# A change to a kernel

A Trainium2 kernel in Tile for eight cores. Each change is traced through the code before it is run; then its result is given, and at the end why.

## The inputs

From the reference program:

~~~python
kernel_name = 'mk_prb_d1_jaxref_r4_65530d'
_drawn_inputs = setup_float32
def setup_float32(seed: int=0):
    np.random.seed(seed)
    _w = jnp.asarray
    def _L0_attn_setup():
        import jax, jax.numpy as jnp
        import numpy as np
        B, S, D_MODEL, N_HEADS = (2, 512, 512, 16)
        HEAD_DIM = D_MODEL // N_HEADS
        ROPE_BASE = 10000.0
        def _rope_cos_sin(seq_len, head_dim, dtype):
            inv_freq = 1.0 / ROPE_BASE ** (jnp.arange(0, head_dim, 2, dtype=jnp.float32) / head_dim)
            t = jnp.arange(seq_len, dtype=jnp.float32)
            freqs = jnp.outer(t, inv_freq)
            emb = jnp.concatenate([freqs, freqs], axis=-1)
            return (jnp.cos(emb).astype(dtype), jnp.sin(emb).astype(dtype))
        def _rotate_half(x):
            half = x.shape[-1] // 2
            return jnp.concatenate([-x[..., half:], x[..., :half]], axis=-1)
        def _apply_rope(q, k):
            cos, sin = _rope_cos_sin(q.shape[2], q.shape[3], q.dtype)
            cos = cos[None, None]
            sin = sin[None, None]
            q = q * cos + _rotate_half(q) * sin
            k = k * cos + _rotate_half(k) * sin
            return (q, k)
        key = jax.random.key(0)
        kx, kq, kk, kv, ko = jax.random.split(key, 5)
        s = 1.0 / np.sqrt(D_MODEL)
        return {'x': jax.random.normal(kx, (B, S, D_MODEL), dtype=jnp.float32), 'Wq': jax.random.normal(kq, (D_MODEL, D_MODEL), dtype=jnp.float32) * s, 'Wk': jax.random.normal(kk, (D_MODEL, D_MODEL), dtype=jnp.float32) * s, 'Wv': jax.random.normal(kv, (D_MODEL, D_MODEL), dtype=jnp.float32) * s, 'Wo': jax.random.normal(ko, (D_MODEL, D_MODEL), dtype=jnp.float32) * s}
    _L0_attn_in = _L0_attn_setup()
    def _L0_ffn_setup():
        import jax, jax.numpy as jnp
        import numpy as np
        NUM_EXPERTS_PER_TOK = 2
        key = jax.random.key(0)
        k1, k2, k3, k4 = jax.random.split(key, 4)
        B, S, D, O, E = (4, 512, 512, 512, 8)
        x = jax.random.normal(k1, (B, S, D), dtype=jnp.float32)
        gate_w = jax.random.normal(k2, (E, D), dtype=jnp.float32) * (1.0 / np.sqrt(D))
        expert_w = jax.random.normal(k3, (E, O, D), dtype=jnp.float32) * (1.0 / np.sqrt(D))
        expert_b = jax.random.normal(k4, (E, O), dtype=jnp.float32) * 0.01
        return {'x': x, 'gate_w': gate_w, 'expert_w': expert_w, 'expert_b': expert_b}
    _L0_ffn_in = _L0_ffn_setup()
    _d = {'L0_attn_x': _L0_attn_in['x'], 'L0_attn_Wq': _L0_attn_in['Wq'], 'L0_attn_Wk': _L0_attn_in['Wk'], 'L0_attn_Wv': _L0_attn_in['Wv'], 'L0_attn_Wo': _L0_attn_in['Wo'], 'L0_ffn_gate_w': _L0_ffn_in['gate_w'], 'L0_ffn_expert_w': _L0_ffn_in['expert_w'], 'L0_ffn_expert_b': _L0_ffn_in['expert_b']}
    _x0 = _d['L0_attn_x']
    _d['L0_attn_x'] = jax.random.normal(jax.random.fold_in(jax.random.key(0), 1), (8, 512, 512), dtype=_x0.dtype)
    del _x0
    return _d
def setup_float32(seed=0):
    import zlib
    import numpy as np
    out = dict(_drawn_inputs(seed))
    spreads = {}
    factors = {'L0_ffn_expert_b': 8.0}
    for name, (base, spread) in spreads.items():
        noise = np.random.default_rng([zlib.crc32(name.encode()), seed]).standard_normal(out[name].shape)
        drawn = base * np.exp(spread * noise) if base else spread * noise
        out[name] = jnp.asarray(drawn.astype(out[name].dtype))
    for name, factor in factors.items():
        out[name] = (out[name] * factor).astype(out[name].dtype)
    return out
def setup_inputs():
    return {k: jnp.asarray(v).astype(jnp.bfloat16) for k, v in setup_float32(0).items()}
~~~

## The kernel

This version passes the check below.

~~~python
import numpy as np
from concourse import bass, mybir
from concourse.libnrt import (
    PhysicalAddress,
    get_dma_mask_from_physical,
    logical_to_physical_core_id,
)
DT = mybir.dt
BF = DT.bfloat16
FH = DT.float16
F32 = DT.float32
I32 = DT.int32
U16 = DT.uint16
AF = mybir.ActivationFunctionType
ALU = mybir.AluOpType
ET = mybir.EngineType
AX = mybir.AxisListType
S, D, H, HD, E = 512, 512, 16, 32, 8
C = 64
NT = S // 128
def input_shard_spec():
    return {"L0_attn_x": (("core_a", "core_b", "hbm"), None, None)}
def _rope_tables():
    import ml_dtypes
    inv = 1.0 / 10000.0 ** (np.arange(0, HD, 2, dtype=np.float32) / HD)
    fr = np.outer(np.arange(S, dtype=np.float32), inv)
    emb = np.concatenate([fr, fr], axis=-1).T
    t = np.concatenate([np.tile(np.cos(emb), (4, 1)), np.tile(np.sin(emb), (4, 1))], axis=1)
    return t.astype(ml_dtypes.bfloat16)
def _mats():
    import ml_dtypes
    perm = np.zeros((128, 128), np.float32)
    for q in range(4):
        for o in range(32):
            if o < 16:
                perm[32 * q + o + 16, 32 * q + o] = -1.0
            else:
                perm[32 * q + o - 16, 32 * q + o] = 1.0
    before = np.triu(np.ones((128, 128), np.float32), 1)
    ones = np.ones((128, 128), np.float32)
    return np.concatenate([perm, before, ones], axis=1).astype(ml_dtypes.bfloat16)
def _consts():
    import ml_dtypes
    io8 = np.tile(np.arange(E, dtype=np.float32), (128, 1))
    io64 = np.tile(np.arange(1, C + 1, dtype=np.float32), (128, 1))
    t = np.concatenate([_rope_tables().astype(np.float32), io8, io64], axis=1)
    return t.astype(ml_dtypes.bfloat16)
def _sel():
    import ml_dtypes
    return np.repeat(np.eye(E, dtype=np.float32), 128, axis=1).astype(ml_dtypes.bfloat16)
def kernel(tc, ins, outs):
    nc = tc.nc
    x_d = ins["L0_attn_x"]
    out = outs[0]
    v, sc, g, pe = nc.vector, nc.scalar, nc.gpsimd, nc.tensor
    d_mats = nc.inline_tensor(_mats())
    d_cst = nc.inline_tensor(_consts())
    d_sel = nc.inline_tensor(_sel())
    keys_np = np.concatenate([np.tile(np.arange(S), (128, 1)), np.arange(128)[:, None] + 128 * np.arange(NT)[None, :]], axis=1)
    d_keys = nc.inline_tensor(keys_np.astype(np.float32))
    scale = 1.0 / float(np.sqrt(np.float32(HD)))
    with (
        tc.sbuf_pool(name="sb", bufs=1) as sb,
        tc.sbuf_pool(name="wk", bufs=2) as wk,
        tc.sbuf_pool(name="pTp", bufs=5) as pTp,
        tc.sbuf_pool(name="sw", bufs=1) as sw,
        tc.sbuf_pool(name="rq", bufs=4) as rq,
        tc.sbuf_pool(name="rp", bufs=5) as rp,
        tc.psum_pool(name="pss", bufs=2) as pss,
        tc.psum_pool(name="psm", bufs=2) as psm,
        tc.psum_pool(name="pso", bufs=2) as pso,
    ):
        every = sb.tile([128, E, NT, D], BF, name="every")
        x = sb.tile([128, NT, D], BF, name="x")
        xr = x_d[0].rearrange("(t p) d -> p t d", p=128)
        mats = sb.tile([128, 384], BF, name="mats")
        cst = sb.tile([128, 2 * S + E + C], BF, name="cst")
        sel = sb.tile([8, E, 128], BF, name="sel")
        gw = sb.tile([8, D], BF, name="gw")
        eb = sb.tile([8, D], BF, name="eb")
        wT = {}
        xT = sb.tile([128, 4, S], BF, name="xT")
        def load(k, src):
            wT[k] = sb.tile([128, 4, 512], BF, name="w" + str(k))
            nc.sync.dma_start_transpose(out=wT[k][:], in_=src)
        sc.preload_act_table_set("natural_log_exp_and_others")
        nc.sync.dma_start(out=x[:, 0:1], in_=xr[:, 0:1])
        nc.scalar.dma_start(out=x[:, 1:2], in_=xr[:, 1:2])
        nc.sync.dma_start(out=x[:, 2:3], in_=xr[:, 2:3])
        nc.scalar.dma_start(out=x[:, 3:4], in_=xr[:, 3:4])
        nc.scalar.dma_start(out=mats[:], in_=d_mats[:, :])
        load("Wq", ins["L0_attn_Wq"][:, :])
        load("Wk", ins["L0_attn_Wk"][:, :])
        nc.sync.dma_start(out=cst[:], in_=d_cst[:, :])
        nc.sync.dma_start(out=gw[:], in_=ins["L0_ffn_gate_w"][:, :])
        nc.sync.dma_start_transpose(out=xT[:], in_=x_d[0])
        load("Wv", ins["L0_attn_Wv"][:, :])
        nc.sync.dma_start(out=eb[:], in_=ins["L0_ffn_expert_b"][:, :])
        nc.sync.dma_start(out=sel[:].rearrange("p e m -> p (e m)"), in_=d_sel[:, :])
        for e in range(E):
            load(e, ins["L0_ffn_expert_w"][e])
            if e == 4:
                load("Wo", ins["L0_attn_Wo"][:, :])
        cos, sin = cst[:, 0:512], cst[:, 512:1024]
        io8 = cst[:, 2 * S : 2 * S + E]
        io64 = cst[:, 2 * S + E :]
        perm, before, ones = (mats[:, 128 * k : 128 * k + 128] for k in range(3))
        warm = sb.tile([128, 512], BF, name="warm")
        v.memset(warm[:].bitcast(F32), 0.0)
        pw = pso.tile([128, S], F32, name="pw", tag="o")
        for k in range(8):
            pe.matmul(pw[:], lhsT=warm[:, 0:128], rhs=warm[:], start=True, stop=True)
        ident = sb.tile([128, 128], BF, name="ident")
        idn = ident[:]
        g.memset(idn, 1.0)
        g.affine_select(
            out=idn, in_=idn, pattern=[[-1, 128]], compare_op=ALU.is_equal, fill=0.0, base=0, channel_multiplier=1
        )
        for t in range(NT):
            g.memset(every[:, 1:, t].bitcast(F32), 0.0)
        eps = sb.tile([128, 1], F32, name="eps")
        v.memset(eps[:], 1e-5)
        onef = sb.tile([128, 128], F32, name="onef")
        g.memset(onef[:], 1.0)
        xnT = sb.tile([128, 4, S], BF, name="xnT")
        xn = sb.tile([128, NT, D], BF, name="xn")
        st = sb.tile([128, NT, 6], F32, name="st")
        mv = sb.tile([128, NT, 2], F32, name="mv")
        rs = sb.tile([128, NT], F32, name="rs")
        nm = sb.tile([128, NT], F32, name="nm")
        def stats(t):
            v.bn_stats(st[:, t, :], x[:, t, :])
            v.bn_aggr(mv[:, t, :], st[:, t, :])
            sc.activation(rs[:, t : t + 1], mv[:, t, 1:2], AF.Ln, bias=eps[:])
            sc.activation(rs[:, t : t + 1], rs[:, t : t + 1], AF.Exp, scale=-0.5)
        def normalise(t):
            v.tensor_scalar(xn[:, t, :], x[:, t, :], mv[:, t, 0:1], rs[:, t : t + 1], op0=ALU.subtract, op1=ALU.mult)
            tp = psm.tile([128, 4, 128], BF, name="tp", tag="m")
            for d in range(4):
                pe.transpose(tp[:, d, :], xn[:, t, d * 128 : d * 128 + 128], idn)
            sc.activation(xnT[:, :, t * 128 : t * 128 + 128], tp[:], AF.Copy)
        gT = sb.tile([128, 4, 8], BF, name="gT")
        shp = [128, NT, E]
        L = sb.tile([128, NT, E], F32, name="L")
        top = sb.tile([128, NT, 8], F32, name="top")
        ti = sb.tile([128, NT, 8], U16, name="ti")
        w12 = sb.tile([128, 2, NT], F32, name="w12")
        e2 = sb.tile([128, NT], F32, name="e2")
        gs = sb.tile([128, E], F32, name="gs")
        wg = sb.tile([128, NT, E], BF, name="wg")
        oh = sb.tile([128, 2, NT, E], F32, name="oh")
        wgT = sb.tile([8, S], BF, name="wgT")
        mk = sb.tile([128, NT, E], BF, name="mk")
        slot = sb.tile([128, NT, E], F32, name="slot")
        one = [sb.tile([128, E, C], BF, name="one%d" % i) for i in range(NT)]
        onew = [sb.tile([128, E, C], BF, name="onew%d" % i) for i in range(NT)]
        Xs = [sb.tile([128, 4, E, 2 * C], BF, name="Xs%d" % p) for p in range(2)]
        ys = [sb.tile([128, E, D], BF, name="ys%d" % p) for p in range(2)]
        bk = [sb.tile([128, E, 128], BF, name="bk%d" % p) for p in range(2)]
        def gate_weights():
            tg = psm.tile([128, 4, 8], BF, name="tg", tag="m")
            for d in range(4):
                pe.transpose(tg[:, d, :], gw[:, d * 128 : d * 128 + 128], idn[0:8, 0:8])
            v.tensor_copy(gT[:], tg[:])
        def gate():
            pl = psm.tile([128, NT + 1, E], F32, name="pl", tag="m")
            for d in range(4):
                pe.matmul(pl[:, NT, :], lhsT=ones, rhs=gT[:, d, :], start=d == 0, stop=d == 3)
            for t in range(NT):
                for d in range(4):
                    pe.matmul(pl[:, t, :], lhsT=xT[:, d, t * 128 : t * 128 + 128], rhs=gT[:, d, :], start=d == 0, stop=d == 3)
            v.tensor_copy(gs[:], pl[:, NT, :])
            v.tensor_tensor(L[:], gs[:, None, :].to_broadcast(shp), nm[:, :, None].to_broadcast(shp), op=ALU.mult)
            v.tensor_tensor(L[:], L[:], pl[:, 0:NT, :], op=ALU.add)
            for t in range(NT):
                v.max(top[:, t, :], L[:, t, :])
            for t in range(NT):
                v.max_index(ti[:, t, :], top[:, t, :], L[:, t, :])
            for k in range(2):
                v.tensor_tensor(oh[:, k], io8[:, None, :].to_broadcast(shp), ti[:, :, k : k + 1].to_broadcast(shp), op=ALU.is_equal)
            v.tensor_tensor(mk[:], oh[:, 0], oh[:, 1], op=ALU.add)
        def place():
            pp = psm.tile([128, NT, E], F32, name="pp", tag="m")
            pe.matmul(pp[:].rearrange("p t e -> p (t e)"), lhsT=before, rhs=mk[:].rearrange("p t e -> p (t e)"), start=True, stop=True)
            v.scalar_tensor_tensor(slot[:], pp[:], 1.0, mk[:], op0=ALU.add, op1=ALU.mult)
        sh = [128, E, C]
        def mark(i):
            v.tensor_tensor(
                one[i][:],
                io64[:, None, :].to_broadcast(sh),
                slot[:, i, :, None].to_broadcast(sh),
                op=ALU.is_equal,
            )
        def differ():
            v.tensor_tensor(e2[:], top[:, :, 1], top[:, :, 0], op=ALU.subtract)
            v.tensor_tensor(e2[:], e2[:], rs[:], op=ALU.mult)
        def weigh():
            sc.activation(e2[:], e2[:], AF.Exp)
            v.tensor_scalar(w12[:, 0], e2[:], 1.0, None, op0=ALU.add)
            v.reciprocal(w12[:, 0], w12[:, 0])
            v.tensor_tensor(w12[:, 1], e2[:], w12[:, 0], op=ALU.mult)
            for k in range(2):
                v.tensor_tensor(oh[:, k], oh[:, k], w12[:, k, :, None].to_broadcast(shp), op=ALU.mult)
            v.tensor_tensor(wg[:], oh[:, 0], oh[:, 1], op=ALU.add)
        def weigh_marks(i):
            g.tensor_tensor(onew[i][:], one[i][:], wg[:, i, :, None].to_broadcast(sh), op=ALU.mult)
        def dispatch(i):
            p, h = i // 2, i % 2
            for dd in range(2):
                pd = pss.tile([128, 2, E * C], F32, name="pd", tag="s")
                for k in range(2):
                    d = 2 * dd + k
                    pe.matmul(
                        pd[:, k, :],
                        lhsT=xn[:, i, d * 128 : d * 128 + 128],
                        rhs=one[i][:].rearrange("p e c -> p (e c)"),
                        start=True,
                        stop=True,
                    )
                src = pd[:].rearrange("p k (e c) -> p k e c", e=E)
                dst = Xs[p][:, 2 * dd : 2 * dd + 2, :, h * C : h * C + C]
                if dd == 0 or i < 2:
                    sc.activation(dst, src, AF.Copy)
                else:
                    v.tensor_copy(dst, src)
        def expert(p, e):
            py = pso.tile([128, D], F32, name="py", tag="o")
            for d in range(4):
                pe.matmul(py[:], lhsT=Xs[p][:, d, e, :], rhs=wT[e][:, d, :], start=d == 0, stop=d == 3)
            if e % 2 == 0:
                sc.activation(ys[p][:, e, :], py[:], AF.Copy)
            else:
                v.tensor_copy(ys[p][:, e, :], py[:])
        def back(p):
            pb = psm.tile([128, E, 128], BF, name="pb", tag="m")
            for e in range(E):
                for h in range(2):
                    pe.transpose(pb[h * C : h * C + C, e, :], onew[2 * p + h][:, e, :], idn, tile_position=(0, h * C))
            sc.activation(bk[p][:], pb[:], AF.Copy)
        def gate_transposed():
            tw = psm.tile([8, S], BF, name="tw", tag="m")
            for t in range(NT):
                pe.transpose(tw[:, t * 128 : t * 128 + 128], wg[:, t, :], idn)
            v.tensor_copy(wgT[:], tw[:])
        qk = sb.tile([128, 4, 2, S], BF, name="qk")
        t12 = {}
        pqs = {}
        def rotations(z, oo):
            for b in range(2):
                pq = pqs[z, oo]
                qs = rq.tile([128, S], BF, name="qs")
                sc.activation(qs[:], pq[b], AF.Copy)
                t1 = rp.tile([128, S], BF, name="t1")
                t2 = rp.tile([128, S], BF, name="t2")
                v.tensor_tensor(t2[:], qs[:], sin, op=ALU.mult)
                g.tensor_tensor(t1[:], qs[:], cos, op=ALU.mult)
                t12[z, 2 * oo + b] = t1, t2
        def q_product():
            for oo in range(2):
                pq = pss.tile([128, 2, S], F32, name="pq", tag="s")
                pqs[0, oo] = [pq[:, 0], pq[:, 1]]
            stats(0)
            stats(1)
            normalise(0)
            for t in range(NT):
                if t + 2 < NT:
                    stats(t + 2)
                if t + 1 < NT:
                    normalise(t + 1)
                ts = slice(t * 128, t * 128 + 128)
                for o in range(4):
                    for d in range(4):
                        pe.matmul(
                            pqs[0, o // 2][o % 2][:, ts],
                            lhsT=wT["Wq"][:, d, o * 128 : o * 128 + 128],
                            rhs=xnT[:, d, ts],
                            start=d == 0,
                            stop=d == 3,
                        )
            v.tensor_scalar(nm[:], mv[:, :, 0], -1.0, None, op0=ALU.mult)
        def k_product(oo):
            if oo:
                pq = pss.tile([128, 2, S], F32, name="pq", tag="s")
                pq = [pq[:, 0], pq[:, 1]]
            else:
                pq = [pso.tile([128, S], F32, name="pq", tag="o")[:] for _ in range(2)]
            for b in range(2):
                for d in range(4):
                    c0 = (2 * oo + b) * 128
                    pe.matmul(pq[b], lhsT=wT["Wk"][:, d, c0 : c0 + 128], rhs=xnT[:, d, :], start=d == 0, stop=d == 3)
            pqs[1, oo] = pq
        def rotate(z, o):
            t1, t2 = t12[z, o]
            pr = pso.tile([128, S], F32, name="pr", tag="o")
            pe.matmul(pr[:], lhsT=perm, rhs=t2[:], start=True, stop=True)
            v.tensor_tensor(qk[:, o, z], pr[:], t1[:], op=ALU.add)
        V = sb.tile([128, NT, H, HD + 1], BF, name="V")
        g.memset(V[:, :, :, HD : HD + 1], 1.0)
        def values(t):
            pv = psm.tile([128, D], F32, name="pv", tag="m")
            for d in range(4):
                pe.matmul(pv[:], lhsT=xnT[:, d, t * 128 : t * 128 + 128], rhs=wT["Wv"][:, d, :], start=d == 0, stop=d == 3)
            sc.activation(V[:, t, :, 0:HD], pv[:].rearrange("p (h d) -> p h d", d=HD), AF.Copy)
        mine = sb.tile([128, NT, D], BF, name="mine")
        sums = sb.tile([128, NT, H], F32, name="sums")
        aTs = sb.tile([128, NT, 4, 128], BF, name="aTs")
        ds = bass.ds
        def transposed(i, at):
            tpa = psm.tile([128, 4, 128], BF, name="tpa", tag="m")
            atf = at[:].rearrange("p h d -> p (h d)")
            for d in range(4):
                pe.transpose(tpa[:, d, :], atf[:, d * 128 : d * 128 + 128], idn)
            v.tensor_copy(aTs[:, ds(i, 1)], tpa[:, None])
        ats, avs, pTs = {}, {}, {}
        def scores(i, q):
            n = (i + 1) * 128
            ps = [pss.tile([128, 2, 512], F32, name="ps", tag="s") for _ in range(2)]
            for j in range(i + 1):
                for r in range(4):
                    p0 = 32 * r
                    pe.matmul(
                        ps[r // 2][:, r % 2, j * 128 : j * 128 + 128],
                        lhsT=qk[p0 : p0 + 32, q, 1, j * 128 : j * 128 + 128],
                        rhs=qk[p0 : p0 + 32, q, 0, i * 128 : i * 128 + 128],
                        start=True,
                        stop=True,
                        tile_position=(p0, 0),
                    )
            for k in range(2):
                pT = pTp.tile([128, 2, 512], BF, name="pT")
                sc.activation(pT[:, :, 0:n], ps[k][:, :, 0:n], AF.Exp, scale=scale)
                g.affine_select(
                    out=pT[:, :, i * 128 : n],
                    in_=pT[:, :, i * 128 : n],
                    pattern=[[0, 2], [1, 128]],
                    compare_op=ALU.is_ge,
                    fill=0.0,
                    base=0,
                    channel_multiplier=-1,
                )
                pTs[i, 2 * q + k] = pT
        def mix(i, hp):
            z, pT = hp // 4, pTs.pop((i, hp))
            if hp == 0:
                ats[i] = wk.tile([128, H, HD], BF, name="at")
            if hp % 4 == 0:
                avs[i, z] = psm.tile([128, 8, HD + 1], F32, name="av", tag="m")
            av, at = avs[i, z], ats[i]
            for hh in range(2):
                h = 2 * hp + hh
                for j in range(i + 1):
                    pe.matmul(
                        av[:, h % 8, :],
                        lhsT=pT[:, hh, j * 128 : j * 128 + 128],
                        rhs=V[:, j, h, :],
                        start=j == 0,
                        stop=j == i,
                    )
            if hp % 4 == 3:
                sm = sums[:, i, 8 * z : 8 * z + 8]
                v.tensor_copy(sm[:, :, None], av[:, :, HD : HD + 1])
                rc = wk.tile([128, 8], F32, name="rc")
                v.reciprocal(rc[:], sm)
                v.tensor_tensor(at[:, 8 * z : 8 * z + 8, :], av[:, :, 0:HD], rc[:, :, None].to_broadcast([128, 8, HD]), op=ALU.mult)
        at_s = sw.tile([128, H, HD], BF, name="at_s")
        keys = sw.tile([128, S + NT], F32, name="keys")
        def safe_heads(i, o):
            for r in range(4):
                p0 = 32 * r
                h = o * 4 + r
                ps = pss.tile([128, 2, 512], F32, name="ps", tag="s")
                qh = sw.tile([32, 1, 128], BF, name="qh")
                kh = sw.tile([32, 1, S], BF, name="kh")
                sc.activation(qh[:], qk[p0 : p0 + 32, ds(o, 1), 0, ds(i * 128, 128)], AF.Copy)
                sc.activation(kh[:], qk[p0 : p0 + 32, ds(o, 1), 1, :], AF.Copy)
                pe.matmul(ps[:, 0, :], lhsT=qh[:, 0, :], rhs=kh[:, 0, :], start=True, stop=True)
                sf = sw.tile([128, 512], F32, name="sf")
                v.tensor_scalar(sf[:], keys[:, 0:S], keys[:, ds(i + S, 1)], -3.0e38, op0=ALU.is_gt, op1=ALU.mult)
                v.scalar_tensor_tensor(sf[:], ps[:, 0, :], scale, sf[:], op0=ALU.mult, op1=ALU.add)
                mx = sw.tile([128, 1], F32, name="mx")
                v.reduce_max(mx[:], sf[:], axis=AX.X)
                v.tensor_scalar(sf[:], sf[:], mx[:], None, op0=ALU.subtract)
                P = sw.tile([128, 512], BF, name="P")
                sc.activation(P[:], sf[:], AF.Exp)
                tpp = psm.tile([128, 4, 128], BF, name="tpp", tag="m")
                for j in range(NT):
                    pe.transpose(tpp[:, j, :], P[:, j * 128 : j * 128 + 128], idn)
                PT = sw.tile([128, 4, 128], BF, name="PT")
                v.tensor_copy(PT[:], tpp[:])
                av = psm.tile([128, 1, HD + 1], F32, name="av", tag="m")
                for j in range(NT):
                    pe.matmul(
                        av[:, 0, :],
                        lhsT=PT[:, j, :],
                        rhs=V[:, j, ds(h, 1), :].rearrange("p a c -> p (a c)"),
                        start=j == 0,
                        stop=j == NT - 1,
                    )
                rc = sw.tile([128, 1], F32, name="rcs")
                v.reciprocal(rc[:], av[:, 0, HD : HD + 1])
                v.tensor_scalar(at_s[:, ds(h, 1), :], av[:, :, 0:HD], rc[:], None, op0=ALU.mult)
        pos = {}
        def combine(i, c0, c1, es=range(E)):
            p, h = i // 2, i % 2
            if es[0] == 0:
                pos[i, c0] = pso.tile([128, D], F32, name="po", tag="o")
            for e in es:
                pe.matmul(
                    pos[i, c0][:, c0:c1],
                    lhsT=bk[p][h * C : h * C + C, e, :],
                    rhs=ys[p][h * C : h * C + C, e, c0:c1],
                    start=e == 0,
                    stop=False,
                    tile_position=(h * C, 0),
                )
        def dense(i):
            po = pso.tile([128, D], F32, name="po", tag="o")
            for e in range(E):
                pb = psm.tile([128, 128], F32, name="pb", tag="m")
                pe.matmul(pb[:], lhsT=sel[:, e, :], rhs=wgT[:, ds(i * 128, 128)], start=True, stop=True)
                wb = sw.tile([128, 128], BF, name="wb")
                sc.activation(wb[:], pb[:], AF.Copy)
                xe = sw.tile([128, 4, 128], BF, name="xe")
                v.tensor_tensor(xe[:], xnT[:, :, ds(i * 128, 128)], wb[:, None, :].to_broadcast([128, 4, 128]), op=ALU.mult)
                for d in range(4):
                    pe.matmul(po[:], lhsT=xe[:, d, :], rhs=wT[e][:, d, :], start=e == 0 and d == 0, stop=False)
            return po
        def complete(i, c0, c1, po=None):
            po = po or pos.pop((i, c0))
            pe.matmul(po[:, c0:c1], lhsT=wgT[:, ds(i * 128, 128)], rhs=eb[:, c0:c1], start=False, stop=False)
            for d in range(4):
                lhsT = aTs[:, ds(i, 1), d, :].rearrange("p a t -> p (a t)")
                pe.matmul(po[:, c0:c1], lhsT=lhsT, rhs=wT["Wo"][:, d, c0:c1], start=False, stop=d == 3)
            v.tensor_tensor(mine[:, ds(i, 1), c0:c1], po[:, None, c0:c1], x[:, ds(i, 1), c0:c1], op=ALU.add)
        def send(k, i, c0, c1):
            recv = cc.sems[k]
            for arm in tc.SwitchCoreId([ET.Pool], n=128):
                r = arm.logical % 8
                base = arm.logical - r
                phys = [logical_to_physical_core_id(base + q, arm.node_id_4) for q in range(8)]
                if r == 0:
                    if k == 0:
                        cc.wait_entry_barrier(synchronizes=[every[:]])
                    inc = sum(bin(get_dma_mask_from_physical(phys[q], phys[0])).count("1") for q in range(1, 8))
                    cc.wait_inc(recv, inc, acquire=[every[:, :, i, c0:c1]])
                else:
                    pa = PhysicalAddress.from_phys(phys[0])
                    cc.remote_dma(
                        every[:, r, i, c0:c1],
                        mine[:, i, c0:c1],
                        remote_sem=recv,
                        pid=pa.pnc,
                        routing_id=pa.rid,
                        dma_engine_mask=get_dma_mask_from_physical(phys[r], phys[0]),
                    )
            o_i = out[:, i * 128 : i * 128 + 128, c0:c1].rearrange("b p d -> p b d")
            nc.sync.dma_start(out=o_i[:, 0], in_=mine[:, i, c0:c1])
            nc.sync.dma_start(out=o_i[:, 1:8], in_=every[:, 1:8, i, c0:c1])
        group = [list(range(8))]
        flag = sb.tile([128, 1], F32, name="flag")
        flags = sb.tile([128, 8, 1], F32, name="flags")
        ri = sb.tile([128, 1], I32, name="ri")
        def check():
            ok = sb.tile([128, NT * H], F32, name="ok")
            oks = sb.tile([128, 1], F32, name="oks")
            sf = sums[:].rearrange("p t h -> p (t h)")
            v.tensor_scalar(ok[:], sf, 1e-25, None, op0=ALU.is_ge)
            v.scalar_tensor_tensor(ok[:], sf, 1e25, ok[:], op0=ALU.is_le, op1=ALU.mult)
            v.reduce_sum(oks[:], ok[:], axis=AX.X)
            most = sb.tile([128, 1], F32, name="most")
            v.reduce_max(most[:], slot[:].rearrange("p t e -> p (t e)"), axis=AX.X)
            v.tensor_scalar(most[:], most[:], float(C), None, op0=ALU.is_le)
            v.tensor_tensor(oks[:], oks[:], most[:], op=ALU.mult)
            pc = psm.tile([128, 1], F32, name="pc", tag="m")
            pe.matmul(pc[:], lhsT=onef[:], rhs=oks[:], start=True, stop=True)
            v.tensor_scalar(flag[:], pc[:], float(128 * NT * H) - 0.5, None, op0=ALU.is_lt)
        cc = None
        with tc.manual_schedule(engines={ET.PE, ET.Pool, ET.DVE, ET.Activation}):
            q_product()
            gate_weights()
            rotations(0, 0)
            rotations(0, 1)
            k_product(0)
            gate()
            k_product(1)
            rotate(0, 0)
            rotate(0, 1)
            place()
            mark(0)
            mark(1)
            rotations(1, 0)
            values(0)
            rotations(1, 1)
            differ()
            values(1)
            dispatch(0)
            weigh()
            rotate(1, 0)
            rotate(1, 1)
            weigh_marks(0)
            weigh_marks(1)
            values(2)
            mark(2)
            dispatch(1)
            mark(3)
            rotate(0, 2)
            rotate(0, 3)
            values(3)
            expert(0, 0)
            dispatch(2)
            expert(0, 1)
            weigh_marks(2)
            weigh_marks(3)
            dispatch(3)
            pairs = [(i, q) for i in range(NT) for q in range(4)]
            fill = [(4, expert, (0, 2)), (1, rotate, (1, 2)), (1, rotate, (1, 3))]
            fill += [(4, expert, (0, e)) for e in range(3, E)]
            fill += [(2, gate_transposed, ()), (2, back, (0,))]
            fill += [(4, expert, (1, e)) for e in range(E)]
            fill += [(2, back, (1,))]
            for e in range(0, E, 2):
                fill += [(1, combine, (0, 0, 512, (e, e + 1))), (1, combine, (1, 0, 512, (e, e + 1)))]
            fill += [(5, complete, (0, 0, 512)), (0, send, (0, 0, 0, 512))]
            fill += [(5, complete, (1, 0, 512)), (0, send, (1, 1, 0, 512))]
            for e in range(0, E, 2):
                fill += [(1, combine, (2, 0, 512, (e, e + 1))), (1, combine, (3, 0, 256, (e, e + 1)))]
            fill += [(5, complete, (2, 0, 512)), (0, send, (2, 2, 0, 512))]
            total = float(sum(f[0] for f in fill))
            done = 0.0
            n = len(pairs)
            def step(u):
                nonlocal done
                if u < n:
                    i, q = pairs[u]
                    scores(i, q)
                while fill and done < total * (u + 1) / (n + 1):
                    c, f, a = fill.pop(0)
                    f(*a)
                    done += c
                if u:
                    i, q = pairs[u - 1]
                    mix(i, 2 * q)
                    mix(i, 2 * q + 1)
                    if q == 1 and i > 0:
                        transposed(i - 1, ats[i - 1])
            for u in range(7):
                step(u)
            g.memset(every[:, 0, 0, 0:2].bitcast(F32), 0.0)
        with (
            tc.collective(replica_groups=group, shared_outs=[every[:], flags[:]], sems=NT + 2) as cc,
            tc.manual_schedule(engines={ET.PE, ET.Pool}),
        ):
            for u in range(7, n + 1):
                step(u)
            for c, f, a in fill:
                f(*a)
            combine(3, 256, 512)
            transposed(3, ats[3])
            complete(3, 0, 256)
            send(3, 3, 0, 256)
            complete(3, 256, 512)
            send(4, 3, 256, 512)
            check()
            cc.remote_dma_broadcast_einops(flags[:], flag[:], remote_sem=cc.sems[NT + 1], repeat="R p f -> S p R f")
            cc.wait_inc(cc.sems[NT + 1], 16, acquire=[flags[:]])
            v.reduce_sum(flag[:], flags[:].rearrange("p r f -> p (r f)"), axis=AX.X)
            v.tensor_copy(ri[:], flag[:])
        rv = nc.values_load(ri[0:1, 0:1], min_val=0, max_val=8)
        with tc.If(rv > 0):
            nc.sync.dma_start(out=keys[:], in_=d_keys[:, :])
            with tc.For_i(0, NT, 1) as i:
                with tc.For_i(0, 4, 1) as o:
                    safe_heads(i, o)
                transposed(i, at_s)
                complete(i, 0, 512, dense(i))
            with tc.collective(replica_groups=group, shared_outs=[every[:]], sems=1) as cc2:
                cc2.remote_dma_broadcast_einops(every[:], mine[:], remote_sem=cc2.sems[0], repeat="R p t d -> S p R t d")
                cc2.wait_inc(cc2.sems[0], 16, acquire=[every[:]])
            nc.sync.dma_start(out=out.rearrange("b (t p) d -> p b t d", p=128), in_=every[:])
~~~

## The check

Each version is built for the chip and then run in the instruction-level simulator with its race detector on. The run must end, and the outputs must be finite and agree with the reference within bounds. A version can fail by a data race, a semaphore race, a deadlock, NaN or inf, wrong values, a read of memory that it has not written, or a refusal by the build. The simulator fills memory that was never written with NaN and refuses most reads of bytes that still belong to an earlier tile. Tile gives a tile its slot at its first write; tiles of one tag take their slots in the order in which the code first writes them, while other ready work may be reordered; a deadlock over slots is found when the kernel is built.

## Change 1, to the kernel above

~~~diff
--- before.py
+++ after.py
@@ -101,6 +101,7 @@
             load(e, ins["L0_ffn_expert_w"][e])
             if e == 4:
                 load("Wo", ins["L0_attn_Wo"][:, :])
+        pid = nc.sync.partition_id()
         cos, sin = cst[:, 0:512], cst[:, 512:1024]
         io8 = cst[:, 2 * S : 2 * S + E]
         io64 = cst[:, 2 * S + E :]
@@ -116,8 +117,6 @@
         g.affine_select(
             out=idn, in_=idn, pattern=[[-1, 128]], compare_op=ALU.is_equal, fill=0.0, base=0, channel_multiplier=1
         )
-        for t in range(NT):
-            g.memset(every[:, 1:, t].bitcast(F32), 0.0)
         eps = sb.tile([128, 1], F32, name="eps")
         v.memset(eps[:], 1e-5)
         onef = sb.tile([128, 128], F32, name="onef")
@@ -432,30 +431,19 @@
                 lhsT = aTs[:, ds(i, 1), d, :].rearrange("p a t -> p (a t)")
                 pe.matmul(po[:, c0:c1], lhsT=lhsT, rhs=wT["Wo"][:, d, c0:c1], start=False, stop=d == 3)
             v.tensor_tensor(mine[:, ds(i, 1), c0:c1], po[:, None, c0:c1], x[:, ds(i, 1), c0:c1], op=ALU.add)
+        pieces = []
         def send(k, i, c0, c1):
-            recv = cc.sems[k]
-            for arm in tc.SwitchCoreId([ET.Pool], n=128):
-                r = arm.logical % 8
-                base = arm.logical - r
-                phys = [logical_to_physical_core_id(base + q, arm.node_id_4) for q in range(8)]
-                if r == 0:
-                    if k == 0:
-                        cc.wait_entry_barrier(synchronizes=[every[:]])
-                    inc = sum(bin(get_dma_mask_from_physical(phys[q], phys[0])).count("1") for q in range(1, 8))
-                    cc.wait_inc(recv, inc, acquire=[every[:, :, i, c0:c1]])
-                else:
-                    pa = PhysicalAddress.from_phys(phys[0])
-                    cc.remote_dma(
-                        every[:, r, i, c0:c1],
-                        mine[:, i, c0:c1],
-                        remote_sem=recv,
-                        pid=pa.pnc,
-                        routing_id=pa.rid,
-                        dma_engine_mask=get_dma_mask_from_physical(phys[r], phys[0]),
-                    )
-            o_i = out[:, i * 128 : i * 128 + 128, c0:c1].rearrange("b p d -> p b d")
-            nc.sync.dma_start(out=o_i[:, 0], in_=mine[:, i, c0:c1])
-            nc.sync.dma_start(out=o_i[:, 1:8], in_=every[:, 1:8, i, c0:c1])
+            cc.remote_dma_broadcast_einops(every[:, :, i, c0:c1], mine[:, i, c0:c1], remote_sem=cc.sems[k], repeat="R p d -> S p R d")
+            pieces.append((k, i, c0, c1))
+        def receive():
+            k, i, c0, c1 = pieces.pop(0)
+            cc.wait_inc(cc.sems[k], 16, acquire=[every[:, :, i, c0:c1]])
+            outs_.append((i, c0, c1))
+        outs_ = []
+        def write():
+            for i, c0, c1 in outs_:
+                o_i = out[:, i * 128 : i * 128 + 128, c0:c1].rearrange("b p d -> p b d")
+                nc.sync.dma_start(out=o_i, in_=every[:, :, i, c0:c1])
         group = [list(range(8))]
         flag = sb.tile([128, 1], F32, name="flag")
         flags = sb.tile([128, 8, 1], F32, name="flags")
@@ -516,24 +504,27 @@
             fill = [(4, expert, (0, 2)), (1, rotate, (1, 2)), (1, rotate, (1, 3))]
             fill += [(4, expert, (0, e)) for e in range(3, E)]
             fill += [(2, gate_transposed, ()), (2, back, (0,))]
-            fill += [(4, expert, (1, e)) for e in range(E)]
-            fill += [(2, back, (1,))]
+            fill += [(4, expert, (1, e)) for e in range(6)]
             for e in range(0, E, 2):
                 fill += [(1, combine, (0, 0, 512, (e, e + 1))), (1, combine, (1, 0, 512, (e, e + 1)))]
             fill += [(5, complete, (0, 0, 512)), (0, send, (0, 0, 0, 512))]
-            fill += [(5, complete, (1, 0, 512)), (0, send, (1, 1, 0, 512))]
+            fill += [(5, complete, (1, 0, 512)), (0, receive, ()), (0, send, (1, 1, 0, 512))]
+            fill += [(4, expert, (1, e)) for e in range(6, 8)]
+            fill += [(2, back, (1,)), (0, receive, ())]
             for e in range(0, E, 2):
                 fill += [(1, combine, (2, 0, 512, (e, e + 1))), (1, combine, (3, 0, 256, (e, e + 1)))]
             fill += [(5, complete, (2, 0, 512)), (0, send, (2, 2, 0, 512))]
             total = float(sum(f[0] for f in fill))
             done = 0.0
             n = len(pairs)
+            def ready(u, c, f, a):
+                return f is not complete or u >= (a[0] + 1) * 4 + 3
             def step(u):
                 nonlocal done
                 if u < n:
                     i, q = pairs[u]
                     scores(i, q)
-                while fill and done < total * (u + 1) / (n + 1):
+                while fill and done < total * (u + 1) / (n + 1) and ready(u, *fill[0]):
                     c, f, a = fill.pop(0)
                     f(*a)
                     done += c
@@ -561,8 +552,14 @@
             complete(3, 256, 512)
             send(4, 3, 256, 512)
             check()
+            receive()
             cc.remote_dma_broadcast_einops(flags[:], flag[:], remote_sem=cc.sems[NT + 1], repeat="R p f -> S p R f")
             cc.wait_inc(cc.sems[NT + 1], 16, acquire=[flags[:]])
+            receive()
+            receive()
+            for arm in tc.Switch({ET.SP: pid}, 8):
+                if arm == 0:
+                    write()
             v.reduce_sum(flag[:], flags[:].rearrange("p r f -> p (r f)"), axis=AX.X)
             v.tensor_copy(ri[:], flag[:])
         rv = nc.values_load(ri[0:1, 0:1], min_val=0, max_val=8)
~~~

### Trace

**1. The diff, hunk by hunk.**
- Setup: `pid = nc.sync.partition_id()` puts a core index on SP.
- The loop `g.memset(every[:, 1:, t].bitcast(F32), 0.0)` goes. It zeroed blocks 1 to 7 of `every`.
- `send` changes from point-to-point writes into core 0 to a broadcast into block R of `every` on all cores, on `cc.sems[k]`. `receive` pops a piece and waits for 16. `write` stores all pieces to `out`.
- `fill`: experts (1,6), (1,7) and `back(1)` move behind the completes of rows 0 and 1; two `receive` entries appear. Tags touched: "o" (`py`, `po`) and "m" (`pb`).
- `ready` holds a `complete` until a step number.
- Tail: three more `receive` calls, and `write()` inside `tc.Switch({ET.SP: pid}, 8)`, arm 0.

**2. The work list by hand.** Is `cc` still `None` when a `send` is traced? The total cost is 95: 4+2+20+4+24+8+10+8+2+8+5. The limit at step u is 95(u+1)/17.
- u=0: limit 5.59; `expert(0,2)` gives 4, the two rotates give 6. `scores(0,2)` at u=2 therefore still finds `rotate(1,2)` done.
- u=6: limit 39.1; the count reaches 42 at `expert(1,2)`. No `send` in the first block.
- u=8: limit 50.3; reaches 54 with `expert(1,5)`.
- u=9 and u=10: limits 55.9 and 61.5; eight combines, count 62.
- u=11: limit 67.06; `complete(0)` gives 67, `send(0)`, and `complete(1)` gives 72.
- u=12: limit 72.6; `receive`, `send(1)`, `expert(1,6)`, 76.
- u=13: `expert(1,7)`, 80. u=14: `back(1)`, `receive`, combines to 84.
- u=15: combines to 90. u=16: `complete(2)`, 95, and the loop stops.

`send(2)` remains and `for c, f, a in fill` issues it. Every `send` lies in the block where `cc` is bound.

**3. Does `complete` read `aTs` before it is written?** `transposed(i - 1, ...)` runs when `pairs[u - 1]` has q=1, so rows 0, 1, 2 are transposed at u=6, 10, 14. The completes fall at u=11, 11, 16, and `ready` asks for 7, 11, 15. Row 3 is transposed just before `complete(3, 0, 256)`. The order holds on PE, and the DVE copy is a tracked dependency.

**4. Slots of tag "o", two of them.** Could an `expert` want a slot while two `po` accumulations are open? Combines of rows 0 and 1 open both at u=9. Until `complete(1)` at u=11 only `scores` (tag "s"), `mix` and `transposed` (tag "m") intervene. Experts (1,6) and (1,7) come after both completes. Rows 2 and 3 open both again from u=14, after `back(1)`. `combine(3, 256, 512)` needs a slot after `complete(2)` has released one. No cycle.

**5. Data for the moved experts.** Rows 0 and 1 use p=0, so `bk[0]` and `ys[0]`, filled by `back(0)` and experts (0,0..7). Rows 2 and 3 read `ys[1][..., e, :]` and `bk[1]` from u=14; experts 6 and 7 are at u=12 and 13, and `back(1)` precedes the combines at u=14. All written first. The open accumulations each begin with `start=e == 0` in their own `po` tile, and live tiles do not share a bank, so no start flag clears a neighbour's bits.

**6. Pieces and waits.** Sends append k=0,1,2,3,4. Receives: k=0 at u=12 (after `send(0)`), k=1 at u=14 (after `send(1)`), k=2 after `check()`, k=3 and k=4 after the flag wait. Five pops of five pieces, never of an empty list. Semaphores 0 to 4 each carry one broadcast, and `cc.sems[NT + 1]` is 5 of six. No increment can satisfy another wait.

Is 16 the right amount? The old count summed mask bits over seven senders. The new call is the one used by `flags`, which waits for 16 on the same kind of broadcast over the same group, so the printed code gives the increment. The pattern `"R p d -> S p R d"` matches source [128, d] and destination [128, 8, d], as `"R p f -> S p R f"` matches `flags`.

**7. Do the cores wait on each other in a ring?** Pool is in program order. Every core issues `send(0)` before `receive` of k=0, `send(1)` before k=1, and sends 2 to 4 before k=2. Any entry wait apart, a core's `send(0)` depends only on its own earlier work. Affine selects queued behind a receive feed later pieces, never the awaited one. No ring forms.

**8. Removed memset and removed entry wait.** Who writes `every` before `write` reads it? For each piece all eight senders fill R=0..7, including core 0 itself. Pieces cover rows 0, 1, 2 whole and row 3 as 0:256 and 256:512. All bytes of `every` are written, and the acquires name the same slices.

The remaining `g.memset(every[:, 0, 0, 0:2]...)` now touches bytes that remote writes also target. It is traced before the collective, whose `shared_outs=[every[:], flags[:]]` names the tile. The explicit `wait_entry_barrier` is gone; the fallback's `cc2` broadcast into `every` has none either. Whether the broadcast waits for entry internally is not printed, and is the residual risk.

**9. Crossbar transposes beside remote writes.** Every core now sends and receives. The Trainium skill's page on debugging hangs warns of a cycle in which each core transposes while it both receives and sends. A core's `send(0)` needs `combine(0)` over all eight experts and `complete(0)` with `Wo`, which need every transposed weight, `Wq`, `Wk`, `Wv` and, through the gate, `xT`. A core that issues `send(0)` thus has no transpose left in flight, so these broadcasts cannot close the cycle.

**10. Output store.** `write` pairs `o_i` [128, 8, d] with `every[:, :, i, c0:c1]` [128, 8, d]; the last dimension is contiguous and partitions lead in SBUF. It is traced after all five acquires, so the SP DMAs depend on the waits. `outs_` is bound before any call. `mine` is no longer read by output DMAs.

Cores 1 to 7 now leave `out` unwritten on this path. Earlier they stored their own row in block 0 and zeros in the others, which cannot match the reference, so the comparison can only have used core 0. `partition_id` equal to 0 on that core is assumed; its definition is not printed. `pid` is read on SP and used on SP.

**11. Flag path.** `check` writes `flag`, Pool receives k=2, then the flag broadcast and its wait follow as before. The reduction that overwrites `flag` still follows the acquire of `flags`. `values_load` comes after the block.

**12. Weighing.** No slot, count, shape or order fails in the printed lines. The riskiest new access is the read of the whole of `every` on core 0; it is closed by `cc.wait_inc(cc.sems[k], 16, acquire=[every[:, :, i, c0:c1]])` over five pieces that cover the tile. What is left is the unseen behaviour of the entry barrier in the broadcast and of `tc.Switch` inside the collective. The forecast is a pass.

Verdict before the run: it passes the check (chance of passing: 75 in 100).

### Result

The version passed the check.

## Why change 1 passed

A near version read memory that it had not written, or went out of bounds:

~~~text
concourse.bass_interp.WorkerFailure: Worker process crashed during simulation: 1 (exit code 1), 2 (exit code 1), 3 (exit code 1), 4 (exit code 1), 5 (exit code 1), 6 (exit code 1), 7 (exit code 1), 8 (exit code 1)
Worker 1 raised RuntimeError: Attempt to read data for sbuf tensor aTs_225 (id: 66) accessed memory that's uninitialized
(The other workers' errors are in this exception's `raised`, and on stderr.)
~~~

From that version to this one:

~~~diff
--- before.py
+++ after.py
@@ -505,10 +505,10 @@
             fill += [(4, expert, (0, e)) for e in range(3, E)]
             fill += [(2, gate_transposed, ()), (2, back, (0,))]
+            fill += [(4, expert, (1, e)) for e in range(6)]
             for e in range(0, E, 2):
                 fill += [(1, combine, (0, 0, 512, (e, e + 1))), (1, combine, (1, 0, 512, (e, e + 1)))]
             fill += [(5, complete, (0, 0, 512)), (0, send, (0, 0, 0, 512))]
-            fill += [(4, expert, (1, e)) for e in range(4)]
             fill += [(5, complete, (1, 0, 512)), (0, receive, ()), (0, send, (1, 1, 0, 512))]
-            fill += [(4, expert, (1, e)) for e in range(4, 8)]
+            fill += [(4, expert, (1, e)) for e in range(6, 8)]
             fill += [(2, back, (1,)), (0, receive, ())]
             for e in range(0, E, 2):
@@ -518,4 +518,6 @@
             done = 0.0
             n = len(pairs)
+            def ready(u, c, f, a):
+                return f is not complete or u >= (a[0] + 1) * 4 + 3
             def step(u):
                 nonlocal done
@@ -523,5 +525,5 @@
                     i, q = pairs[u]
                     scores(i, q)
-                while fill and done < total * (u + 1) / (n + 1):
+                while fill and done < total * (u + 1) / (n + 1) and ready(u, *fill[0]):
                     c, f, a = fill.pop(0)
                     f(*a)
~~~

The place most easily broken is the read of `aTs` in `complete`, which the work list places by cost (alone in the near version, with `ready` as a guard in the passing one). `transposed(i - 1, ...)` runs at u=6, 10 and 14 for rows 0 to 2, and within a step it comes after the `while` loop.

In the near version the total is also 95, so the limit at u is 95(u+1)/17. Cost stands at 30 after `back(0)` and 38 after the eight combines. At u=6 the limit is 39.1, so `complete(0, 0, 512)` runs before that step's `transposed(0, ...)`. The same happens to row 1: cost 59 against a limit of 61.5 at u=10. The message, uninitialized `aTs_225`, names the tile but no row; row 0 is the likely first.

The passing version puts six experts (24) before those combines. `complete(0, 0, 512)` then starts at cost 62, at u=11, and row 1 follows in the same step; row 2 comes at u=16. All follow their transposes. `ready` demands u of at least 7, 11 and 15, but on this list it never delays anything: the moved experts alone suffice, and `ready` is a guard. The rule, that a tile must be written before it is read in traced order, comes from the message and the code.

The trace in hindsight. Step 3 decided it: u=6, 10, 14 against 11, 11, 16, and the recount agrees, as does the list in step 2. Step 7 is false in "Affine selects queued behind a receive": here `cc.wait_inc` on the `cc.sems` slots, without `block_collective=True`, executes nothing and holds no engine; later accesses to the acquired `every` slices wait. Step 11's "Pool receives k=2" repeats this. The no-ring finding stands. Steps 8, 10 and 12 left the broadcast's entry handling, `partition_id` and `tc.Switch` to unprinted lines; in the simulator the pass settles these, not on a chip. Step 12 ranked the read of `every` riskiest, though the near version broke at `aTs`.

To carry over. When filler work is placed by a cost budget, recompute the step of each consumer after every reordering and compare it with the step, and the place inside the step, where its operand is written.
